# Two residual layer-normed graph layers: neighbour averaging, then graph-masked attention

A Trainium2 kernel in raw Bass, and a series of changes to it. Each change is traced through the code, then its result is given.

The first layer computes `x @ W0 + b0` in split high and low parts, turns `adj` chunk by chunk into a 0/1 matrix, transposes it on the tensor engine and accumulates the product in banks 0 to 3 of `ps`, while the evacuations sum the degrees. The result is divided by degree, added to `x` and layer-normed in `y`. The second layer prepares folded query-key weights, graph ids and values, then runs a 32-pass loop that forms one 128-row block of scores, applies softmax and the graph mask, multiplies by `v`, layer-norms and stores through `fin`. Tensors of the two layers share SBUF bytes through allocation stacks that are closed before the next is opened. Hand-written semaphores order the five engine queues, with `g_chain` ordering dependent vector instructions inside the loop.

## The reference

~~~python
import numpy as np
import jax
import jax.numpy as jnp
def _softmax(x, axis=-1):
    return jax.nn.softmax(x, axis=axis)
def _gelu(x):
    return jax.nn.gelu(x, approximate=True)
def _silu(x):
    return jax.nn.silu(x)
def _sigmoid(x):
    return jax.nn.sigmoid(x)
def _layernorm(x, axis=-1, eps=1e-05):
    m = jnp.mean(x, axis=axis, keepdims=True)
    v = jnp.var(x, axis=axis, keepdims=True)
    return (x - m) / jnp.sqrt(v + eps)
def _scatter_add(tgt, idx, src, axis=0):
    return tgt.at[idx].add(src)
def _segment_sum(src, seg, n):
    return jax.ops.segment_sum(src, seg, n)
kernel_name = 'mk_adj_resnorm_d2_adj_r2_02f29c'
def setup_inputs(seed: int=0):
    np.random.seed(seed)
    _w = jnp.asarray
    def _rec_inputs():
        import jax
        import jax.numpy as jnp
        _gk = jax.random.key(seed)
        x = -0.0002928 + 1 * jax.random.normal(jax.random.fold_in(_gk, 1), (4096, 256), jnp.float32)
        _a = jax.random.bernoulli(jax.random.fold_in(_gk, 2), 0.00390625, (4096, 4096))
        _a = jnp.logical_or(_a, jnp.swapaxes(_a, -1, -2))
        _a = jnp.logical_or(_a, jnp.eye(4096, dtype=bool))
        _af = _a.astype(jnp.float32)
        adj = _af
        return (x, adj)
    x, adj = _rec_inputs()
    def _L0_gnn_setup():
        import jax, jax.numpy as jnp
        import numpy as np
        N = 4096
        F_IN = 256
        F_OUT = 256
        DENSITY = 0.01
        key = jax.random.key(seed)
        k_x, k_adj, k_w, k_b = jax.random.split(key, 4)
        input_features = jax.random.normal(k_x, (N, F_IN), dtype=jnp.float32)
        adj = (jax.random.uniform(k_adj, (N, N)) < DENSITY).astype(jnp.float32)
        idx = jnp.arange(N)
        adj = adj.at[idx, idx].set(1.0)
        W = jax.random.normal(k_w, (F_IN, F_OUT), dtype=jnp.float32) / np.sqrt(F_IN)
        b = jax.random.normal(k_b, (F_OUT,), dtype=jnp.float32) * 0.01
        return {'input_features': input_features, 'adj': adj, 'W': W, 'b': b}
    _L0_gnn_all = _L0_gnn_setup()
    _L0_gnn_in = {k: v for k, v in _L0_gnn_all.items() if k in ('W', 'b')}
    del _L0_gnn_all
    def _L1_gnn_setup():
        import jax, jax.numpy as jnp
        import numpy as np
        N = 2048
        DIM_IN = 256
        DIM_Q = 256
        DIM_K = 256
        N_GRAPHS = 32
        key = jax.random.key(seed)
        ks = jax.random.split(key, 9)
        x = jax.random.normal(ks[0], (N, DIM_IN), dtype=jnp.float32)
        b = jax.random.normal(ks[1], (N, N), dtype=jnp.float32)
        edge_encoding = jax.random.normal(ks[2], (N, N), dtype=jnp.float32)
        ptr = jnp.arange(N_GRAPHS + 1, dtype=jnp.int64) * (N // N_GRAPHS)
        s_in = 1.0 / np.sqrt(DIM_IN)
        Wq = jax.random.normal(ks[3], (DIM_Q, DIM_IN), dtype=jnp.float32) * s_in
        bq = jnp.zeros((DIM_Q,), dtype=jnp.float32)
        Wk = jax.random.normal(ks[4], (DIM_K, DIM_IN), dtype=jnp.float32) * s_in
        bk = jnp.zeros((DIM_K,), dtype=jnp.float32)
        Wv = jax.random.normal(ks[5], (DIM_K, DIM_IN), dtype=jnp.float32) * s_in
        bv = jnp.zeros((DIM_K,), dtype=jnp.float32)
        return {'x': x, 'b': b, 'edge_encoding': edge_encoding, 'ptr': ptr, 'Wq': Wq, 'bq': bq, 'Wk': Wk, 'bk': bk, 'Wv': Wv, 'bv': bv}
    _L1_gnn_all = _L1_gnn_setup()
    _L1_gnn_in = {k: v for k, v in _L1_gnn_all.items() if k in ('ptr', 'Wq', 'bq', 'Wk', 'bk', 'Wv', 'bv')}
    del _L1_gnn_all
    return {'x': x, 'adj': adj, 'L0_gnn_W': _L0_gnn_in['W'], 'L0_gnn_b': _L0_gnn_in['b'], 'L1_gnn_ptr': _L1_gnn_in['ptr'], 'L1_gnn_Wq': _L1_gnn_in['Wq'], 'L1_gnn_bq': _L1_gnn_in['bq'], 'L1_gnn_Wk': _L1_gnn_in['Wk'], 'L1_gnn_bk': _L1_gnn_in['bk'], 'L1_gnn_Wv': _L1_gnn_in['Wv'], 'L1_gnn_bv': _L1_gnn_in['bv']}
def reference(x, adj, L0_gnn_W, L0_gnn_b, L1_gnn_ptr, L1_gnn_Wq, L1_gnn_bq, L1_gnn_Wk, L1_gnn_bk, L1_gnn_Wv, L1_gnn_bv):
    import jax
    import jax.numpy as jnp
    def _L0_gnn_ref(input_features, adj, W, b):
        import jax, jax.numpy as jnp
        import numpy as np
        N = 4096
        F_IN = 256
        F_OUT = 256
        DENSITY = 0.01
        A = (adj != 0).astype(input_features.dtype)
        hidden = input_features @ W + b
        deg = jnp.sum(A, axis=0)
        return A @ hidden / deg[:, None]
    def _L1_gnn_ref(x, b, edge_encoding, ptr, Wq, bq, Wk, bk, Wv, bv):
        import jax, jax.numpy as jnp
        import numpy as np
        N = 2048
        DIM_IN = 256
        DIM_Q = 256
        DIM_K = 256
        N_GRAPHS = 32
        n = x.shape[0]
        graph_id = jnp.searchsorted(ptr, jnp.arange(n), side='right') - 1
        mask = graph_id[:, None] == graph_id[None, :]
        query = x @ Wq.T + bq
        key = x @ Wk.T + bk
        value = x @ Wv.T + bv
        scale = 1.0 / jnp.sqrt(jnp.float32(query.shape[-1]))
        a = jnp.where(mask, query @ key.T * scale, 0.0)
        scores = (a + b + edge_encoding) * jnp.where(mask, 1.0, -1000000.0)
        softmax = jax.nn.softmax(scores, axis=-1) * mask
        return softmax @ value
    x = _layernorm(x + _L0_gnn_ref(x, adj, L0_gnn_W, L0_gnn_b), axis=-1)
    x = _layernorm(x + _L1_gnn_ref(x, adj, adj, L1_gnn_ptr, L1_gnn_Wq, L1_gnn_bq, L1_gnn_Wk, L1_gnn_bk, L1_gnn_Wv, L1_gnn_bv), axis=-1)
    return x
_drawn_inputs = setup_inputs
def setup_inputs(seed=0):
    import zlib
    import numpy as np
    out = dict(_drawn_inputs(seed))
    spreads = {'L1_gnn_bq': (0.0, 2.0), 'L1_gnn_bk': (0.0, 2.0), 'L1_gnn_bv': (0.0, 0.1)}
    factors = {'L0_gnn_b': 5.663}
    for name, (base, spread) in spreads.items():
        noise = np.random.default_rng([zlib.crc32(name.encode()), seed]).standard_normal(out[name].shape)
        drawn = base * np.exp(spread * noise) if base else spread * noise
        out[name] = jnp.asarray(drawn.astype(out[name].dtype))
    for name, factor in factors.items():
        out[name] = (out[name] * factor).astype(out[name].dtype)
    return out
~~~

## The kernel

This version passes the check below.

~~~python
import concourse.bass as bass
from concourse import mybir
from contextlib import ExitStack
def gnn_then_graph_attention(nc, x, adj, W0, b0, ptr, Wq, bq, Wk, bk, Wv, bv, out):
    F32, F32R, BF16, I32 = mybir.dt.float32, mybir.dt.float32r, mybir.dt.bfloat16, mybir.dt.int32
    ALU, ACT, AX = mybir.AluOpType, mybir.ActivationFunctionType, mybir.AxisListType
    P = 128
    N, F = x.shape
    NPTR = ptr.shape[0]
    KT = F // P
    RT = N // P
    ST = 8
    NS = RT // ST
    CW = 512
    NC = N // CW
    JT = CW // P
    SLOTS = 4
    SCALE = float(F) ** -0.5
    EPS = 1e-5
    MASKED = 1e30
    NEG = -1e6
    adj_chunks = adj.rearrange("(s t p) (c w) -> s c p t w", t=ST, p=P, w=CW)
    x_tiles = x.rearrange("(t p) f -> p t f", p=P)
    out_tiles = out.rearrange("(t p) f -> t p f", p=P)
    adj_rows = adj.rearrange("(t p) j -> t p j", p=P)
    ctx = ExitStack()
    with ctx:
        def sem(name):
            return ctx.enter_context(nc.semaphore(name))
        def tensors(stack):
            return lambda name, shape, dt: stack.enter_context(nc.sbuf_tensor(name, shape, dt))
        sb = tensors(ctx)
        y = sb("y", [P, RT, F], F32)
        ident = sb("ident", [P, P], F32)
        identb = sb("identb", [P, P], BF16)
        degp = sb("degp", [P, RT, NS], F32)
        deg = sb("deg", [P, RT], F32)
        rdeg = sb("rdeg", [P, RT], F32)
        zerob = sb("zerob", [P, CW], BF16)
        ps = ctx.enter_context(nc.psum_tensor("ps", [P, 8, 512], F32))
        layer1 = ExitStack()
        sb1 = tensors(layer1)
        hid = sb1("hid", [P, RT, 2 * F], F32R)
        adjb = sb1("adjb", [P, SLOTS, ST, CW], F32)
        anat = sb1("anat", [P, 2, ST, CW], BF16)
        at = sb1("at", [P, JT, ST * P], F32R)
        layer1.close()
        early = ExitStack()
        sbe = tensors(early)
        hid_ = sbe("hid_", [P, RT, 2 * F], F32R)
        adjb_ = sbe("adjb_", [P, SLOTS, ST, CW], F32)
        xT_hi = sbe("xT_hi", [P, 2, KT, 4 * P], F32R)
        xT_lo = sbe("xT_lo", [P, 2, KT, 4 * P], F32R)
        hsum = sbe("hsum", [P, 4, F], F32)
        w0f = sbe("w0f", [P, KT, F], F32)
        w0_hi = sbe("w0_hi", [P, KT, F], F32R)
        w0_lo = sbe("w0_lo", [P, KT, F], F32R)
        b0b = sbe("b0b", [P, F], F32)
        early.close()
        general = ExitStack()
        sbg = tensors(general)
        xT = sbg("xT", [P, KT, N], F32)
        v = sbg("v", [P, RT, F + 1], F32)
        gid_row = sbg("gid_row", [P, N], F32)
        gid_col = sbg("gid_col", [P, RT], F32)
        adjr = sbg("adjr", [P, N], F32)
        sc = sbg("sc", [P, N], F32)
        pT = sbg("pT", [P, RT, P], F32)
        tT = sbg("tT", [P, KT, P], F32)
        inside = sbg("inside", [P, CW], F32)
        same = sbg("same", [P, CW], F32)
        wqf = sbg("wqf", [P, KT, F], F32)
        wkf = sbg("wkf", [P, KT, F], F32)
        wvf = sbg("wvf", [P, KT, F], F32)
        gmat = sbg("gmat", [P, KT, F], F32)
        wvT = sbg("wvT", [P, KT, F + 1], F32)
        bqc = sbg("bqc", [P, KT], F32)
        bkc = sbg("bkc", [P, KT], F32)
        gvec = sbg("gvec", [P, KT], F32)
        bvb = sbg("bvb", [P, F + 1], F32)
        crow = sbg("crow", [P, RT], F32)
        ptri = sbg("ptri", [64, 1], I32)
        ptrf = sbg("ptrf", [64, 1], F32)
        iota = adjr[0:64, :].bitcast(I32)
        geq = sc[0:64, :]
        ones = sbg("ones", [P, P], F32)
        bkc2 = sbg("bkc2", [P, KT], F32)
        stat = sbg("stat", [P, 16], F32)
        res = sbg("res", [P, F], F32)
        fin = sbg("fin", [P, F], F32)
        bstat = sbg("bstat", [P, 6], F32)
        general.close()
        lnb = ExitStack()
        sbl = tensors(lnb)
        xre = sbl("xre", [P, RT, F], F32)
        bst = sbl("bst", [P, RT, 6], F32)
        lnt = sbl("lnt", [P, 6, RT], F32)
        lnb.close()
        ident_ready = sem("ident_ready")
        identb_ready = sem("identb_ready")
        ident_zeroed = sem("ident_zeroed")
        x_loaded = [sem(f"x_loaded{q}") for q in range(4)]
        w0_loaded = sem("w0_loaded")
        w0_hi_ready = sem("w0_hi_ready")
        w0_split = sem("w0_split")
        xt_done = sem("xt_done")
        xt_hi_ready = sem("xt_hi_ready")
        xt_lo_ready = sem("xt_lo_ready")
        hid_done = sem("hid_done")
        hsum_ready = sem("hsum_ready")
        hid_hi_ready = sem("hid_hi_ready")
        hid_lo_ready = sem("hid_lo_ready")
        slot_loaded = [sem(f"slot_loaded{q}") for q in range(SLOTS)]
        a_ready = sem("a_ready")
        a_used = sem("a_used")
        t_done = sem("t_done")
        at_ready = [sem(f"at_ready{j}") for j in range(JT)]
        mm_done = sem("mm_done")
        acc_free = sem("acc_free")
        y_raw = sem("y_raw")
        y_stats = sem("y_stats")
        xre_loaded = sem("xre_loaded")
        deg_ready = sem("deg_ready")
        ln = sem("ln")
        std_ready = sem("std_ready")
        xn_ready = sem("xn_ready")
        g_loaded = sem("g_loaded")
        g_ones = sem("g_ones")
        g_iota = sem("g_iota")
        g_ptrf = sem("g_ptrf")
        g_geq = sem("g_geq")
        g_bb = sem("g_bb")
        g_wps = sem("g_wps")
        g_wsb = sem("g_wsb")
        g_gid_ps = sem("g_gid_ps")
        g_gid = sem("g_gid")
        g_xt_ps = sem("g_xt_ps")
        g_xt = sem("g_xt")
        g_v_ps = sem("g_v_ps")
        g_v = sem("g_v")
        g_adj = sem("g_adj")
        g_t_ps = sem("g_t_ps")
        g_t = sem("g_t")
        g_s_ps = sem("g_s_ps")
        g_chain = sem("g_chain")
        g_max = sem("g_max")
        g_exp = sem("g_exp")
        g_p = sem("g_p")
        g_pt_ps = sem("g_pt_ps")
        g_pt = sem("g_pt")
        g_o_ps = sem("g_o_ps")
        g_var = sem("g_var")
        g_std = sem("g_std")
        g_fin = sem("g_fin")
        g_out = sem("g_out")
        block = ctx.enter_context(nc.Block())
        def hid_bank(g, q):
            return 4 + 2 * (g % 2) + q // 2, (q % 2) * F
        def column_chunk(s, n):
            if isinstance(s, int) and s >= 2:
                return n
            return (n + 2 * (s & 1)) & (NC - 1)
        @block.sync
        def _(sp):
            sp.dma_start(w0f[:], W0.rearrange("(k p) f -> p k f", p=P)).then_inc(w0_loaded, 16)
            sp.dma_start(b0b[:], b0[None, :].to_broadcast((P, F))).then_inc(w0_loaded, 16)
            for q in range(4):
                sp.dma_start(y[:, ST * q:ST * (q + 1), :], x_tiles[:, ST * q:ST * (q + 1), :]).then_inc(x_loaded[q], 16)
            for s in range(NS):
                for n in range(NC):
                    if NC * s + n >= SLOTS:
                        sp.wait_ge(a_ready, NC * s + n - SLOTS + 1)
                    sp.dma_start(adjb[:, n % SLOTS], adj_chunks[s, column_chunk(s, n)]).then_inc(slot_loaded[n % SLOTS], 16)
            sp.wait_ge(mm_done, JT * NC * NS)
            sp.dma_start(xre[:], x_tiles).then_inc(xre_loaded, 16)
            sp.wait_ge(xn_ready, RT)
            sp.dma_start(wqf[:], Wq.rearrange("(k p) f -> p k f", p=P)).then_inc(g_loaded, 16)
            sp.dma_start(wkf[:], Wk.rearrange("(k p) f -> p k f", p=P)).then_inc(g_loaded, 16)
            sp.dma_start(wvf[:], Wv.rearrange("(k p) f -> p k f", p=P)).then_inc(g_loaded, 16)
            with nc.allow_non_contiguous_dma("two short columns"):
                sp.dma_start(bqc[:], bq.rearrange("(k p) -> p k", p=P)).then_inc(g_loaded, 16)
                sp.dma_start(bkc[:], bk.rearrange("(k p) -> p k", p=P)).then_inc(g_loaded, 16)
            sp.dma_start(bvb[:, 0:F], bv[None, :].to_broadcast((P, F))).then_inc(g_loaded, 16)
            sp.dma_start(ptri[0:NPTR, :], ptr[:, None]).then_inc(g_loaded, 16)
            with sp.Fori(0, RT) as i:
                sp.wait_ge(g_max, i + 1)
                sp.dma_start(adjr[:], adj_rows[i]).then_inc(g_adj, 16)
                sp.wait_ge(g_fin, i + 2)
                sp.dma_start(out_tiles[i], fin[:]).then_inc(g_out, 16)
                sp.wait_ge(g_out, 16 * i + 16)
                sp.wait_ge(g_loaded, 16 * 7)
        @block.gpsimd
        def _(pool):
            nc.gpsimd.memset(ident[:], 0.0).then_inc(ident_zeroed, 1)
            nc.gpsimd.memset(zerob[:], 0.0).then_inc(ident_zeroed, 1)
            pool.wait_ge(ident_zeroed, 2)
            nc.gpsimd.affine_select(out=ident[:], in_=ident[:], compare_op=ALU.not_equal, fill=1.0, base=0,
                                    pattern=[[-1, P]], channel_multiplier=1).then_inc(ident_ready, 1)
            pool.wait_ge(xn_ready, RT)
            nc.gpsimd.memset(ones[:], 1.0).then_inc(g_ones, 1)
            nc.gpsimd.iota(iota[0:NPTR, :], pattern=[[1, N]], base=0, channel_multiplier=0).then_inc(g_iota, 1)
        @block.tensor
        def _(pe):
            pe.wait_ge(ident_ready, 1)
            def transpose_x(g):
                if g % 2 == 0:
                    pe.wait_ge(x_loaded[g // 2], 16)
                if g >= 2:
                    pe.wait_ge(xt_lo_ready, 2 * (g - 1))
                for k in range(KT):
                    for q in range(4):
                        last = nc.tensor.transpose(ps[:, 2 * (g % 2) + k, q * P:(q + 1) * P],
                                                   y[:, 4 * g + q, k * P:(k + 1) * P], ident[:])
                    last.then_inc(xt_done, 1)
            def hidden(g):
                if g == 0:
                    pe.wait_ge(w0_split, 2)
                pe.wait_ge(xt_lo_ready, 2 * (g + 1))
                if g >= 2:
                    pe.wait_ge(hsum_ready, 4 * (g - 1))
                for q in range(4):
                    bank, col = hid_bank(g, q)
                    passes = [(xT, w, k) for xT, w in ((xT_hi, w0_hi), (xT_hi, w0_lo), (xT_lo, w0_hi)) for k in range(KT)]
                    for i, (xt, w, k) in enumerate(passes):
                        last = nc.tensor.matmul(ps[:, bank, col:col + F], xt[:, g % 2, k, q * P:(q + 1) * P], w[:, k, :],
                                                start=(i == 0), stop=(i == len(passes) - 1))
                    last.then_inc(hid_done, 1)
            transpose_x(0)
            for g in range(RT // 4):
                if g + 1 < RT // 4:
                    transpose_x(g + 1)
                hidden(g)
            pe.wait_ge(identb_ready, 1)
            pe.wait_ge(hsum_ready, RT)
            pe.wait_ge(hid_lo_ready, RT)
            def transposes(k, par, j):
                pe.wait_ge(a_ready, k + 1)
                for t in range(ST):
                    last = nc.tensor.transpose(ps[:, 4 + j, :].bitcast(BF16)[:, t * P:(t + 1) * P],
                                               anat[:, par, t, j * P:(j + 1) * P], identb[:])
                last.then_inc(t_done, 1)
            def products(k, c, j):
                pe.wait_ge(at_ready[j], k + 1)
                for t in range(ST):
                    for half in range(2):
                        last = nc.tensor.matmul(ps[:, t // 2, (t % 2) * F:(t % 2 + 1) * F],
                                                at[:, j, t * P:(t + 1) * P],
                                                hid[:, JT * c + j, half * F:(half + 1) * F],
                                                start=False, stop=False, skip_group_check=True)
                last.then_inc(mm_done, 1)
            def clear_sums():
                for b in range(4):
                    nc.tensor.matmul(ps[:, b, :], identb[:], zerob[:], start=True, stop=True, skip_group_check=True)
            def chunk(s, n, par, ahead=True):
                for j in range(JT):
                    products(NC * s + n, column_chunk(s, n), j)
                    if ahead:
                        transposes(NC * s + n + 1, 1 - par, j)
            for j in range(JT):
                transposes(0, 0, j)
            clear_sums()
            with pe.Fori(0, NS - 1) as s:
                with pe.Fori(0, NC, 2) as n:
                    chunk(s, n, 0)
                    chunk(s, n + 1, 1)
                pe.wait_ge(acc_free, 4 * (s + 1))
                clear_sums()
            with pe.Fori(0, NC - 2, 2) as n:
                chunk(NS - 1, n, 0)
                chunk(NS - 1, n + 1, 1)
            chunk(NS - 1, NC - 2, 0)
            chunk(NS - 1, NC - 1, 1, ahead=False)
            pe.wait_ge(xn_ready, RT)
            pe.wait_ge(g_loaded, 16 * 7)
            pe.wait_ge(g_ones, 1)
            pe.wait_ge(g_bb, 1)
            pe.wait_ge(acc_free, 4 * NS)
            for m in range(KT):
                for k in range(KT):
                    nc.tensor.matmul(ps[:, m, 0:F], wqf[:, k, m * P:(m + 1) * P], wkf[:, k, :],
                                     start=(k == 0), stop=(k == KT - 1))
                for k in range(KT):
                    nc.tensor.transpose(ps[:, 2 + m, k * P:(k + 1) * P], wvf[:, k, m * P:(m + 1) * P], ident[:])
                for col, w, b in ((m, wkf, bqc), (2 + m, wqf, bkc)):
                    for k in range(KT):
                        nc.tensor.matmul(ps[:, 4, col:col + 1], w[:, k, m * P:(m + 1) * P], b[:, k:k + 1],
                                         start=(k == 0), stop=(k == KT - 1))
            for k in range(KT):
                last = nc.tensor.matmul(ps[:, 4, 4:5], ones[:], bkc2[:, k:k + 1], start=(k == 0), stop=(k == KT - 1))
            last.then_inc(g_wps, 1)
            pe.wait_ge(g_geq, 1)
            for t in range(RT):
                last = nc.tensor.matmul(ps[:, 5, t:t + 1], geq[0:NPTR, t * P:(t + 1) * P], ones[0:NPTR, 0:1],
                                        start=True, stop=True)
            last.then_inc(g_gid_ps, 1)
            for c in range(NC):
                pe.wait_ge(g_gid, c + 1)
                nc.tensor.matmul(ps[:, 6, :], ones[0:NPTR, :], geq[0:NPTR, c * CW:(c + 1) * CW],
                                 start=True, stop=True).then_inc(g_gid_ps, 1)
            for g in range(RT // 4):
                for k in range(KT):
                    if g >= 1:
                        pe.wait_ge(g_xt, 2 * (g - 1) + k + 1)
                    else:
                        pe.wait_ge(g_wsb, 1)
                    for q in range(4):
                        last = nc.tensor.transpose(ps[:, k, q * P:(q + 1) * P], y[:, 4 * g + q, k * P:(k + 1) * P], ident[:])
                    last.then_inc(g_xt_ps, 1)
            pe.wait_ge(g_xt, 2 * (RT // 4))
            for t in range(RT):
                if t >= 2:
                    pe.wait_ge(g_v, t - 1)
                for k in range(KT):
                    last = nc.tensor.matmul(ps[:, 2 + t % 2, 0:F + 1], xT[:, k, t * P:(t + 1) * P], wvT[:, k, :],
                                            start=(k == 0), stop=(k == KT - 1))
                last.then_inc(g_v_ps, 1)
            pe.wait_ge(g_v, RT)
            with pe.Fori(0, RT) as i:
                pe.wait_ge(g_fin, i + 1)
                for m in range(KT):
                    for k in range(KT):
                        last = nc.tensor.matmul(ps[:, 0, m * P:(m + 1) * P], gmat[:, k, m * P:(m + 1) * P],
                                                xT[:, k, bass.ts(i, P)], start=(k == 0), stop=(k == KT - 1))
                last.then_inc(g_t_ps, 1)
                pe.wait_ge(g_t, i + 1)
                for c in range(NC):
                    for k in range(KT):
                        last = nc.tensor.matmul(ps[:, c, :], tT[:, k, :], xT[:, k, c * CW:(c + 1) * CW],
                                                start=(k == 0), stop=(k == KT - 1))
                    last.then_inc(g_s_ps, 1)
                pe.wait_ge(g_p, i + 1)
                for c in range(NC):
                    for q in range(JT):
                        j = JT * c + q
                        last = nc.tensor.transpose(ps[:, c, q * P:(q + 1) * P], sc[:, j * P:(j + 1) * P], ident[:])
                    last.then_inc(g_pt_ps, 1)
                pe.wait_ge(g_pt, NC * i + NC)
                for j in range(RT):
                    last = nc.tensor.matmul(ps[:, 0, 0:F], pT[:, j, :], v[:, j, 0:F], start=(j == 0), stop=(j == RT - 1))
                last.then_inc(g_o_ps, 1)
        @block.scalar
        def _(act):
            act.wait_ge(w0_loaded, 32)
            nc.scalar.copy(w0_hi[:], w0f[:]).then_inc(w0_split, 1)
            act.wait_ge(ident_ready, 1)
            nc.scalar.copy(identb[:], ident[:]).then_inc(identb_ready, 1)
            def xt_hi(g):
                for k in range(KT):
                    act.wait_ge(xt_done, 2 * g + k + 1)
                    if g >= 2:
                        act.wait_ge(hid_done, 4 * (g - 1))
                    nc.scalar.copy(xT_hi[:, g % 2, k, :], ps[:, 2 * (g % 2) + k, :]).then_inc(xt_hi_ready, 1)
            xt_hi(0)
            for g in range(RT // 4):
                if g + 1 < RT // 4:
                    xt_hi(g + 1)
                for q in range(4):
                    t = 4 * g + q
                    act.wait_ge(hsum_ready, t + 1)
                    nc.scalar.copy(hid[:, t, 0:F], hsum[:, q, :]).then_inc(hid_hi_ready, 1)
            def evacuate(s, n, j):
                k = NC * s + n
                act.wait_ge(t_done, JT * k + j + 1)
                if not (isinstance(k, int) and k == 0):
                    act.wait_ge(mm_done, JT * (k - 1) + j + 1)
                c = column_chunk(s, n)
                nc.scalar.activation(at[:, j, :], ps[:, 4 + j, :].bitcast(BF16), ACT.Copy,
                                     accum_out=degp[:, JT * c + j, s:s + 1]).then_inc(at_ready[j], 1)
            def take_sums(s):
                act.wait_ge(mm_done, JT * NC * (s + 1))
                for b in (0, 2):
                    nc.scalar.copy(y[:, ST * s + 2 * b:ST * s + 2 * b + 2, :],
                                   ps[:, b, :].rearrange("p (t f) -> p t f", f=F)).then_inc(acc_free, 1)
            act.wait_ge(hid_done, RT)
            for s in range(NS):
                for n in range(NC):
                    for j in range(JT - 1):
                        evacuate(s, n, j)
                    if s >= 1 and n == 0:
                        take_sums(s - 1)
            take_sums(NS - 1)
            act.wait_ge(ln, 3)
            nc.scalar.activation(lnt[:, 3, :], lnt[:, 2, :], ACT.Sqrt).then_inc(std_ready, 1)
            act.wait_ge(g_wps, 1)
            for m in range(KT):
                act.wait_ge(xn_ready, RT)
                nc.scalar.mul(gmat[:, m, :], ps[:, m, 0:F], SCALE)
                nc.scalar.copy(wvT[:, m, 0:F], ps[:, 2 + m, 0:F])
            nc.scalar.mul(gvec[:], ps[:, 4, 0:KT], SCALE)
            nc.scalar.mul(wvT[:, :, F], ps[:, 4, 2:2 + KT], SCALE)
            nc.scalar.mul(bvb[:, F:F + 1], ps[:, 4, 4:5], SCALE).then_inc(g_wsb, 1)
            for g in range(RT // 4):
                for k in range(KT):
                    act.wait_ge(g_xt_ps, 2 * g + k + 1)
                    nc.scalar.copy(xT[:, k, g * CW:(g + 1) * CW], ps[:, k, :]).then_inc(g_xt, 1)
            with act.Fori(0, RT) as i:
                act.wait_ge(g_t_ps, i + 1)
                for m in range(KT):
                    last = nc.scalar.activation(tT[:, m, :], ps[:, 0, m * P:(m + 1) * P], ACT.Identity, bias=gvec[:, m:m + 1])
                last.then_inc(g_t, 1)
                act.wait_ge(g_max, i + 2)
                nc.scalar.activation(sc[:], sc[:], ACT.Exp, bias=stat[:, 0:1], accum_out=stat[:, 1:2]).then_inc(g_exp, 1)
                for c in range(NC):
                    act.wait_ge(g_pt_ps, NC * i + c + 1)
                    nc.scalar.copy(pT[:, JT * c:JT * (c + 1), :], ps[:, c, :].rearrange("p (t w) -> p t w", w=P)).then_inc(g_pt, 1)
                act.wait_ge(g_var, i + 1)
                nc.scalar.activation(stat[:, 5:6], stat[:, 4:5], ACT.Sqrt).then_inc(g_std, 1)
        @block.vector
        def _(dve):
            dve.wait_ge(w0_split, 1)
            nc.vector.tensor_tensor(w0_lo[:], w0f[:], w0_hi[:].bitcast(F32), ALU.subtract).then_inc(w0_split, 1)
            def xt_lo(g):
                for k in range(KT):
                    dve.wait_ge(xt_hi_ready, 2 * g + k + 1)
                    if g >= 2:
                        dve.wait_ge(hid_done, 4 * (g - 1))
                    nc.vector.tensor_tensor(xT_lo[:, g % 2, k, :], ps[:, 2 * (g % 2) + k, :],
                                            xT_hi[:, g % 2, k, :].bitcast(F32), ALU.subtract).then_inc(xt_lo_ready, 1)
            xt_lo(0)
            for g in range(RT // 4):
                if g + 1 < RT // 4:
                    xt_lo(g + 1)
                for q in range(4):
                    t = 4 * g + q
                    bank, col = hid_bank(g, q)
                    dve.wait_ge(hid_done, 4 * g + q // 2 * 2 + 2)
                    if g >= 1:
                        dve.wait_ge(hid_lo_ready, t - 3)
                    last = nc.vector.tensor_tensor(hsum[:, q, :], ps[:, bank, col:col + F], b0b[:], ALU.add)
                    last.then_inc(hsum_ready, 1)
                for q in range(4):
                    t = 4 * g + q
                    dve.wait_ge(hid_hi_ready, t + 1)
                    nc.vector.tensor_tensor(hid[:, t, F:2 * F], hsum[:, q, :], hid[:, t, 0:F].bitcast(F32),
                                            ALU.subtract).then_inc(hid_lo_ready, 1)
            def make_a(s, n):
                k = NC * s + n
                dve.wait_ge(slot_loaded[n % SLOTS], 16 * (k // SLOTS + 1))
                if k >= 2:
                    dve.wait_ge(t_done, JT * (k - 1))
                nc.vector.tensor_scalar(anat[:, n % 2], adjb[:, n % SLOTS], 0.0, None, ALU.not_equal).then_inc(a_ready, 1)
            def evacuate(s, n):
                k, j = NC * s + n, JT - 1
                dve.wait_ge(t_done, JT * k + j + 1)
                if k >= 1:
                    dve.wait_ge(mm_done, JT * (k - 1) + j + 1)
                c = column_chunk(s, n)
                nc.vector.tensor_scalar(at[:, j, :], ps[:, 4 + j, :].bitcast(BF16), 1.0, None, ALU.mult, ALU.add,
                                        accum_out=degp[:, JT * c + j, s:s + 1]).then_inc(at_ready[j], 1)
            def take_sums(s):
                dve.wait_ge(mm_done, JT * NC * (s + 1))
                for b in (1, 3):
                    nc.vector.tensor_copy(y[:, ST * s + 2 * b:ST * s + 2 * b + 2, :],
                                          ps[:, b, :].rearrange("p (t f) -> p t f", f=F)).then_inc(acc_free, 1)
            dve.wait_ge(hid_done, RT)
            for s in range(NS):
                for n in range(NC):
                    k = NC * s + n
                    if k >= 2:
                        evacuate((k - 2) // NC, (k - 2) % NC)
                    if s >= 1 and n == 2:
                        take_sums(s - 1)
                    make_a(s, n)
            evacuate(NS - 1, NC - 2)
            evacuate(NS - 1, NC - 1)
            take_sums(NS - 1)
            for j in range(JT):
                dve.wait_ge(at_ready[j], NC * NS)
            dve.wait_ge(acc_free, 4 * NS)
            nc.vector.reduce_sum(deg[:], degp[:], AX.X).then_inc(deg_ready, 1)
            dve.wait_ge(deg_ready, 1)
            nc.vector.reciprocal(rdeg[:], deg[:]).then_inc(deg_ready, 1)
            dve.wait_ge(deg_ready, 2)
            dve.wait_ge(xre_loaded, 16)
            with dve.Fori(0, RT) as t:
                nc.vector.scalar_tensor_tensor(y[:, t, :], y[:, t, :], rdeg[:, bass.ds(t, 1)], xre[:, t, :],
                                               ALU.mult, ALU.add).then_inc(y_raw, 1)
                dve.wait_ge(y_raw, t + 1)
                nc.vector.bn_stats(bst[:, t, :], y[:, t, :]).then_inc(y_stats, 1)
            dve.wait_ge(y_stats, RT)
            d, m2, var, sd, mean, rs = (lnt[:, q, :] for q in range(6))
            nc.vector.tensor_tensor(d, bst[:, :, 1], bst[:, :, 4], ALU.subtract)
            nc.vector.tensor_tensor(m2, bst[:, :, 2], bst[:, :, 5], ALU.add)
            nc.vector.tensor_tensor(mean, bst[:, :, 1], bst[:, :, 4], ALU.add).then_inc(ln, 1)
            dve.wait_ge(ln, 1)
            nc.vector.tensor_scalar(m2, m2, 1.0 / F, EPS, ALU.mult, ALU.add)
            nc.vector.tensor_scalar(mean, mean, 0.5, None, ALU.mult)
            nc.vector.scalar_tensor_tensor(d, d, 0.25, d, ALU.mult, ALU.mult).then_inc(ln, 1)
            dve.wait_ge(ln, 2)
            nc.vector.tensor_tensor(var, d, m2, ALU.add).then_inc(ln, 1)
            dve.wait_ge(std_ready, 1)
            nc.vector.reciprocal(rs, sd).then_inc(ln, 1)
            dve.wait_ge(ln, 4)
            nc.vector.tensor_tensor(rs, rs, var, ALU.mult).then_inc(ln, 1)
            dve.wait_ge(ln, 5)
            nc.vector.tensor_tensor(rs, rs, sd, ALU.add).then_inc(ln, 1)
            dve.wait_ge(ln, 6)
            nc.vector.tensor_scalar(rs, rs, 0.5, None, ALU.mult).then_inc(ln, 1)
            dve.wait_ge(ln, 7)
            nc.vector.reciprocal(rs, rs).then_inc(ln, 1)
            dve.wait_ge(ln, 8)
            with dve.Fori(0, RT) as t:
                nc.vector.tensor_scalar(y[:, t, :], y[:, t, :], lnt[:, 4, bass.ds(t, 1)], lnt[:, 5, bass.ds(t, 1)],
                                        ALU.subtract, ALU.mult).then_inc(xn_ready, 1)
            dve.wait_ge(g_loaded, 16 * 7)
            dve.wait_ge(xn_ready, RT)
            nc.vector.tensor_tensor(bkc2[:], bqc[:], bkc[:], ALU.mult).then_inc(g_bb, 1)
            nc.vector.tensor_copy(ptrf[0:NPTR, :], ptri[0:NPTR, :]).then_inc(g_ptrf, 1)
            dve.wait_ge(g_ptrf, 1)
            dve.wait_ge(g_iota, 1)
            nc.vector.tensor_scalar(geq[0:NPTR, :], iota[0:NPTR, :], ptrf[0:NPTR, 0:1], None, ALU.is_ge).then_inc(g_geq, 1)
            dve.wait_ge(g_gid_ps, 1)
            nc.vector.tensor_copy(gid_col[:], ps[:, 5, 0:RT]).then_inc(g_gid, 1)
            for c in range(NC):
                dve.wait_ge(g_gid_ps, c + 2)
                nc.vector.tensor_copy(gid_row[:, c * CW:(c + 1) * CW], ps[:, 6, :]).then_inc(g_gid, 1)
            dve.wait_ge(g_wsb, 1)
            for t in range(RT):
                dve.wait_ge(g_v_ps, t + 1)
                nc.vector.tensor_tensor(v[:, t, :], ps[:, 2 + t % 2, 0:F + 1], bvb[:], ALU.add).then_inc(g_v, 1)
            dve.wait_ge(g_gid, NC + 1)
            dve.wait_ge(g_v, RT)
            nc.vector.tensor_copy(crow[:], v[:, :, F]).then_inc(g_chain, 1)
            dve.wait_ge(g_chain, 1)
            nc.vector.memset(stat[:], 0.0).then_inc(g_max, 1)
            nc.vector.memset(fin[:], 0.0).then_inc(g_fin, 1)
            LINKS = 3 * NC + 8
            with dve.Fori(0, RT) as i:
                links = [0]
                def link(ins):
                    links[0] += 1
                    ins.then_inc(g_chain, 1)
                    dve.wait_ge(g_chain, i * LINKS + (links[0] + 1))
                    dve.wait_ge(g_geq, 1)
                gid_i, c_i = gid_col[:, bass.ds(i, 1)], crow[:, bass.ds(i, 1)]
                dve.wait_ge(g_adj, 16 * i + 16)
                for c in range(NC):
                    cols = slice(c * CW, (c + 1) * CW)
                    dve.wait_ge(g_s_ps, NC * i + c + 1)
                    link(nc.vector.scalar_tensor_tensor(inside[:], ps[:, c, :], c_i, adjr[:, cols], ALU.add, ALU.add))
                    nc.vector.tensor_scalar(sc[:, cols], adjr[:, cols], 2 * NEG, None, ALU.mult)
                    nc.vector.tensor_scalar(same[:], gid_row[:, cols], gid_i, None, ALU.is_equal)
                    link(nc.vector.tensor_tensor(inside[:], inside[:], adjr[:, cols], ALU.add))
                    link(nc.vector.copy_predicated(sc[:, cols], same[:].bitcast(I32), inside[:]))
                nc.vector.tensor_reduce(stat[:, 0:1], sc[:], AX.X, ALU.max, negate=True).then_inc(g_max, 1)
                dve.wait_ge(g_exp, i + 1)
                nc.vector.scalar_tensor_tensor(sc[:], gid_row[:], gid_i, sc[:], ALU.is_equal, ALU.mult).then_inc(g_p, 1)
                link(nc.vector.reciprocal(stat[:, 3:4], stat[:, 1:2]))
                dve.wait_ge(g_o_ps, i + 1)
                link(nc.vector.scalar_tensor_tensor(res[:], ps[:, 0, 0:F], stat[:, 3:4], y[:, i, :], ALU.mult, ALU.add))
                link(nc.vector.bn_stats(bstat[:], res[:]))
                link(nc.vector.bn_aggr(stat[:, 6:8], bstat[:]))
                nc.vector.tensor_scalar(stat[:, 4:5], stat[:, 7:8], EPS, None, ALU.add).then_inc(g_var, 1)
                dve.wait_ge(g_std, i + 1)
                link(nc.vector.reciprocal(stat[:, 9:10], stat[:, 5:6]))
                link(nc.vector.scalar_tensor_tensor(stat[:, 9:10], stat[:, 9:10], stat[:, 4:5], stat[:, 5:6], ALU.mult, ALU.add))
                link(nc.vector.tensor_scalar(stat[:, 9:10], stat[:, 9:10], 0.5, None, ALU.mult))
                link(nc.vector.reciprocal(stat[:, 10:11], stat[:, 9:10]))
                nc.vector.tensor_scalar(fin[:], res[:], stat[:, 6:7], stat[:, 10:11], ALU.subtract, ALU.mult).then_inc(g_fin, 1)
                assert links[0] == LINKS, links
def kernel(x, adj, L0_gnn_W, L0_gnn_b, L1_gnn_ptr, L1_gnn_Wq, L1_gnn_bq, L1_gnn_Wk, L1_gnn_bk, L1_gnn_Wv, L1_gnn_bv):
    import numpy as np
    import concourse.bacc as bacc
    from concourse.bass_utils import run_bass_kernel_spmd
    nc = bacc.Bacc("TRN2", target_bir_lowering=False, num_devices=1)
    arrays, args = {}, []
    for name, a in dict(x=x, adj=adj, W0=L0_gnn_W, b0=L0_gnn_b, ptr=L1_gnn_ptr, Wq=L1_gnn_Wq, bq=L1_gnn_bq,
                        Wk=L1_gnn_Wk, bk=L1_gnn_bk, Wv=L1_gnn_Wv, bv=L1_gnn_bv).items():
        a = np.ascontiguousarray(a)
        arrays[f"in_{name}"] = a
        args.append(nc.dram_tensor(f"in_{name}", a.shape, mybir.dt.from_np(a.dtype), kind="ExternalInput").ap())
    out = nc.dram_tensor("out", tuple(x.shape), mybir.dt.float32, kind="ExternalOutput").ap()
    gnn_then_graph_attention(nc, *args, out)
    r = run_bass_kernel_spmd(nc, [arrays], core_ids=[0])
    return r.results[0]["out"]
~~~

## The check

Each version is built for the chip and then run in the instruction-level simulator with its race detector on. The run must end, and the outputs must be finite and agree with the reference within bounds. A version can fail by a data race (a PSUM bank conflict among them), a semaphore race, a deadlock, NaN or inf, wrong values, a read of memory that it has not written, or a refusal by the build. The simulator fills memory that was never written with NaN and refuses most reads of bytes that still belong to an earlier tile.

## Change 1, to the kernel above

~~~diff
--- before.py
+++ after.py
@@ -188,7 +188,6 @@
                 sp.wait_ge(g_fin, i + 2)
                 sp.dma_start(out_tiles[i], fin[:]).then_inc(g_out, 16)
                 sp.wait_ge(g_out, 16 * i + 16)
-                sp.wait_ge(g_loaded, 16 * 7)
         @block.gpsimd
         def _(pool):
             nc.gpsimd.memset(ident[:], 0.0).then_inc(ident_zeroed, 1)
~~~

The change drops the wait for `g_loaded` that closes each pass of the sync engine's output loop, leaving the wait on `g_out` as the last instruction there. Two things are to be checked: whether every reader of the tensors loaded under `g_loaded` waits for them itself, and whether the vector engine's next write to `fin` comes only after the store of `fin` has completed.

`g_loaded` is raised by seven loads, those of `wqf`, `wkf`, `wvf`, `bqc`, `bkc`, `bvb[:, 0:F]` and `ptri`, which makes 7 × 16 = 112. The tensor engine executes `pe.wait_ge(g_loaded, 16 * 7)` ahead of its first matmul on `wqf`. The vector engine executes `dve.wait_ge(g_loaded, 16 * 7)` ahead of `bkc2`, `ptrf` and the additions of `bvb`. The scalar engine writes only column `F` of `bvb`, outside the loaded columns. Both reading engines therefore hold their own wait for all 112.

`fin` is stored in pass i after `sp.wait_ge(g_fin, i + 2)`: the memset gives 1 and each pass adds 1. The store brings `g_out` to 16i + 16, and `sp.wait_ge(g_out, 16 * i + 16)` holds the sync queue until that full count. Only then does pass i + 1 issue its `adjr` load, which brings `g_adj` to 16i + 32. The vector engine opens pass i + 1 by waiting for that value and writes `fin` at the end of the pass. The write follows the completed store.

Verdict: it passes the check.

Result: the version passed the check.

## Change 2, to the kernel above

~~~diff
--- before.py
+++ after.py
@@ -531,7 +531,6 @@
                     links[0] += 1
                     ins.then_inc(g_chain, 1)
                     dve.wait_ge(g_chain, i * LINKS + (links[0] + 1))
-                    dve.wait_ge(g_geq, 1)
                 gid_i, c_i = gid_col[:, bass.ds(i, 1)], crow[:, bass.ds(i, 1)]
                 dve.wait_ge(g_adj, 16 * i + 16)
                 for c in range(NC):
~~~

The change removes the wait on `g_geq` from `link`, so each linked vector instruction is followed by the wait on `g_chain` alone. Two things are to be checked: whether `copy_predicated` and `bn_aggr` read `same`, `inside` and `bstat` only after their writers have finished, and whether the loop's first writes to `sc` follow the tensor engine's last reads of `geq`.

Per chunk the vector queue holds the first `inside` sum, the write of `sc[:, cols]`, the write of `same`, the second `inside` sum and `copy_predicated`. `g_chain` is 1 from the `crow` copy and grows by `LINKS` = 3 × 8 + 8 = 32 per pass, so link n of pass i is complete exactly at 32i + n + 1, the value `link` waits for. The Trainium skill, page "VectorE: DVE Perf Modes", states that a read after a write on this engine is made safe by a semaphore. `sc` and `same` have the second sum in between and the wait on it. `inside` and `bstat` are results of linked instructions. Those reads are ordered.

`geq` is `sc[0:64, :]`. The tensor engine reads it in 32 matmuls that end in one increment of `g_gid_ps`, then in 8 that add one each, to 9. Matmuls complete in program order. `dve.wait_ge(g_gid_ps, c + 2)` asks for 9 at c = 7, before the loop, so every write of `sc` there follows the last read of `geq`.

Verdict: it passes the check.

Result: the version passed the check.

## Change 3, on top of change 1

~~~diff
--- before.py
+++ after.py
@@ -84,6 +84,7 @@
         iota = adjr[0:64, :].bitcast(I32)
         geq = sc[0:64, :]
         ones = sbg("ones", [P, P], F32)
+        settled = sbg("settled", [P, 1], F32)
         bkc2 = sbg("bkc2", [P, KT], F32)
         stat = sbg("stat", [P, 16], F32)
         res = sbg("res", [P, F], F32)
@@ -530,7 +531,6 @@
                     links[0] += 1
                     ins.then_inc(g_chain, 1)
                     dve.wait_ge(g_chain, i * LINKS + (links[0] + 1))
-                    dve.wait_ge(g_geq, 1)
                 gid_i, c_i = gid_col[:, bass.ds(i, 1)], crow[:, bass.ds(i, 1)]
                 dve.wait_ge(g_adj, 16 * i + 16)
                 for c in range(NC):
@@ -540,6 +540,7 @@
                     nc.vector.tensor_scalar(sc[:, cols], adjr[:, cols], 2 * NEG, None, ALU.mult)
                     nc.vector.tensor_scalar(same[:], gid_row[:, cols], gid_i, None, ALU.is_equal)
                     link(nc.vector.tensor_tensor(inside[:], inside[:], adjr[:, cols], ALU.add))
+                    nc.vector.memset(settled[:], 0.0)
                     link(nc.vector.copy_predicated(sc[:, cols], same[:].bitcast(I32), inside[:]))
                 nc.vector.tensor_reduce(stat[:, 0:1], sc[:], AX.X, ALU.max, negate=True).then_inc(g_max, 1)
                 dve.wait_ge(g_exp, i + 1)
@@ -548,6 +549,7 @@
                 dve.wait_ge(g_o_ps, i + 1)
                 link(nc.vector.scalar_tensor_tensor(res[:], ps[:, 0, 0:F], stat[:, 3:4], y[:, i, :], ALU.mult, ALU.add))
                 link(nc.vector.bn_stats(bstat[:], res[:]))
+                nc.vector.memset(settled[:], 0.0)
                 link(nc.vector.bn_aggr(stat[:, 6:8], bstat[:]))
                 nc.vector.tensor_scalar(stat[:, 4:5], stat[:, 7:8], EPS, None, ALU.add).then_inc(g_var, 1)
                 dve.wait_ge(g_std, i + 1)
~~~

The change removes the wait on `g_geq` from `link` and puts a memset of a new one-column buffer, `settled`, before `copy_predicated` and before `bn_aggr`. Two things are to be checked: whether `same`, `sc`, `inside` and `bstat` are complete when those two instructions read them, and whether the repeated writes to `settled`, which raise no semaphore, are ordered among themselves.

The writes of `sc[:, cols]` and `same` stand ahead of the second `inside` sum on the vector queue. That sum goes through `link`, so the queue waits for its `g_chain` count before the memset of `settled` and `copy_predicated`. The queue is strict FIFO, and a read after a write on this engine is safe with a semaphore wait that covers the write; for both earlier writes the sum and the wait on it stand in between. `bn_stats` is linked too, so `bstat` is complete before the second memset and `bn_aggr`. The dropped wait held nothing: the tensor engine passes `pe.wait_ge(g_geq, 1)` before it raises `g_gid_ps`, and the vector engine waits for `g_gid_ps` to reach 9 before the loop.

`settled` takes 8 + 1 = 9 memsets per pass. Each is followed by a linked instruction, `copy_predicated` or `bn_aggr`, which comes after the memset on the strict FIFO queue, and the wait on that link stands before the next memset. The nine writes are thus ordered one after another. The memsets bypass `link`, so `assert links[0] == LINKS, links` still counts 32.

Verdict: it passes the check.

Result: the version passed the check.

## Change 4, to the kernel above

~~~diff
--- before.py
+++ after.py
@@ -81,8 +81,8 @@
         crow = sbg("crow", [P, RT], F32)
         ptri = sbg("ptri", [64, 1], I32)
         ptrf = sbg("ptrf", [64, 1], F32)
-        iota = adjr[0:64, :].bitcast(I32)
-        geq = sc[0:64, :]
+        iota = sbg("iota", [64, N], I32)
+        geq = sbg("geq", [64, N], F32)
         ones = sbg("ones", [P, P], F32)
         bkc2 = sbg("bkc2", [P, KT], F32)
         stat = sbg("stat", [P, 16], F32)
~~~

The change gives `iota` and `geq` SBUF tensors of their own instead of views of `adjr` and `sc`. Two things are to be checked: whether the tensors of `general`, together with those that stay allocated throughout, fit in a partition's usable SBUF, and whether every tensor whose address moves is first written only after the earlier users of those bytes have finished.

The tensors that stay allocated, `y` to `zerob`, take 35,328 bytes per partition: 32,768 for `y` and 2,560 for the rest. Within `general`, `xT` takes 32,768, `v` 32 × 257 × 4 = 32,896, `gid_row`, `adjr`, `sc` and `pT` 16,384 each, and the other tensors up to `ptrf` 16,684, which makes 147,884. A [64, N] tensor of 4-byte elements reserves its 16,384 bytes on every partition, so `iota` brings `general` to 164,268 and the total to 199,596.

The Trainium skill, page "SBUF — State Buffer", gives 224 KiB per partition less 16 KiB for DMA descriptors, which is 212,992 bytes. That leaves about 13,000 for `geq`, which needs 16,384. The allocation does not fit, even before padding.

`ones` and `iota` are written after `pool.wait_ge(xn_ready, RT)`, and the vector engine's `bkc2`, `stat` and `fin` after `dve.wait_ge(xn_ready, RT)`. Both come after `mm_done` has reached 128, the last use of `at`. That order holds, but the build stops earlier, at `geq = sbg("geq", [64, N], F32)`.

Verdict: the build refuses it.

Result: the version was refused by the build.

~~~text
AssertionError: ran out of SBUF while allocating tensor geq (dt.float32[64, 4096]); need 16384B, have 13056B (base=216288, top=229344)
  line 573, in kernel: gnn_then_graph_attention(nc, *args, out)
  line 85, in gnn_then_graph_attention: geq = sbg("geq", [64, N], F32)
  line 31, in <lambda>: return lambda name, shape, dt: stack.enter_context(nc.sbuf_tensor(name, shape, dt))
~~~

## Change 5, on top of change 3

~~~diff
--- before.py
+++ after.py
@@ -153,6 +153,7 @@
         g_var = sem("g_var")
         g_std = sem("g_std")
         g_fin = sem("g_fin")
+        g_stored = sem("g_stored")
         g_out = sem("g_out")
         block = ctx.enter_context(nc.Block())
         def hid_bank(g, q):
@@ -189,6 +190,7 @@
                 sp.wait_ge(g_fin, i + 2)
                 sp.dma_start(out_tiles[i], fin[:]).then_inc(g_out, 16)
                 sp.wait_ge(g_out, 16 * i + 16)
+                sp.sem_inc(g_stored, 1)
         @block.gpsimd
         def _(pool):
             nc.gpsimd.memset(ident[:], 0.0).then_inc(ident_zeroed, 1)
@@ -423,7 +425,7 @@
                 for q in range(4):
                     t = 4 * g + q
                     bank, col = hid_bank(g, q)
-                    dve.wait_ge(hid_done, 4 * g + q // 2 * 2 + 2)
+                    dve.wait_ge(hid_done, t + 1)
                     if g >= 1:
                         dve.wait_ge(hid_lo_ready, t - 3)
                     last = nc.vector.tensor_tensor(hsum[:, q, :], ps[:, bank, col:col + F], b0b[:], ALU.add)
~~~

The change adds a per-pass increment of a new semaphore, `g_stored`, and lets the vector engine start each `hsum` addition once `hid_done` reaches `t + 1`. Two things are to be checked: whether no matmul of `hidden` writes the `ps` bank that the vector engine is reading, and whether the store of `fin` completes before `fin` is written again.

`hid_bank(g, q)` returns bank `4 + 2 * (g % 2) + q // 2` and column `(q % 2) * F`. For g = 0, q = 0 uses bank 4, columns 0 to 255, and q = 1 uses bank 4, columns 256 to 511. In `hidden(0)` the tensor engine issues six matmuls for q = 0, the last of which raises `hid_done` to 1, and goes straight on to the six for q = 1; its `hsum_ready` wait applies only from g = 2.

The vector engine now waits for `t + 1`, which is 1 at t = 0, and reads `ps[:, 4, 0:256]` for `hsum[:, 0, :]`. The q = 1 matmuls raise `hid_done` to 2 only at their end, so nothing orders them against that read. Columns differ, but the bank and all four quadrants are the same. The Trainium skill, page "PSUM — Partial Sum Buffer", says that two engines there at once collide, even on disjoint columns, and that the read returns wrong data.

The store of `fin` keeps its `g_out` wait ahead of the next `adjr` load, so that place holds. The race is on bank 4.

Verdict: it fails with a data race.

Result: the version failed with a data race.

~~~text
PsumBankConflict: PSUM bank conflict (core 0): DVE READ(ps) and the earlier PE WRITE(ps) both use PSUM bank 4, partitions 0-31, and nothing orders them: the earlier instruction is PE instruction #28 and engine DVE is only synchronized with PE instructions through #22. Two engines may not access one 2048-byte PSUM bank within the same 32-partition quadrant at the same time, reads included and whether or not their bytes overlap (here partitions 0-127 on PE and 0-127 on DVE): the bank is one single-ported RAM per partition and the hardware does not arbitrate. On trn2 the NEFF runs to completion and NRT reports TRAINIUM_NC_ERROR_TYPE_PSUM_COLLISION (NRT_EXEC_COMPLETED_WITH_ERR, code 1004), a colliding read can return corrupted data and a colliding Activation or DVE write is mostly dropped; measured for every pairing of a PE write, an Activation read or write and a DVE read or write in one block, clean across quadrants and across banks. Order the two with a semaphore wait, or put them on different banks. (neuron-cc's scheduler fences such pairs, in a pass concourse does not run; Tile serializes the accesses to each PSUM bank.)
[cut]
~~~

## Change 6, on top of change 2

~~~diff
--- before.py
+++ after.py
@@ -60,7 +60,7 @@
         general = ExitStack()
         sbg = tensors(general)
         xT = sbg("xT", [P, KT, N], F32)
-        v = sbg("v", [P, RT, F + 1], F32)
+        v = sbg("v", [P, RT, F], F32)
         gid_row = sbg("gid_row", [P, N], F32)
         gid_col = sbg("gid_col", [P, RT], F32)
         adjr = sbg("adjr", [P, N], F32)
@@ -81,8 +81,8 @@
         crow = sbg("crow", [P, RT], F32)
         ptri = sbg("ptri", [64, 1], I32)
         ptrf = sbg("ptrf", [64, 1], F32)
-        iota = adjr[0:64, :].bitcast(I32)
-        geq = sc[0:64, :]
+        iota = sbg("iota", [64, N], I32)
+        geq = sbg("geq", [64, N], F32)
         ones = sbg("ones", [P, P], F32)
         bkc2 = sbg("bkc2", [P, KT], F32)
         stat = sbg("stat", [P, 16], F32)
@@ -188,7 +188,6 @@
                 sp.wait_ge(g_fin, i + 2)
                 sp.dma_start(out_tiles[i], fin[:]).then_inc(g_out, 16)
                 sp.wait_ge(g_out, 16 * i + 16)
-                sp.wait_ge(g_loaded, 16 * 7)
         @block.gpsimd
         def _(pool):
             nc.gpsimd.memset(ident[:], 0.0).then_inc(ident_zeroed, 1)
~~~

The change narrows `v` to `F` columns, gives `iota` and `geq` their own SBUF tensors, and drops the `g_loaded` wait from the sync engine's output loop. Two things are to be checked: whether the tensors of `general` and those allocated throughout fit in usable SBUF, and whether `v` holds every column that the `bvb` addition writes and the copy into `crow` reads.

The permanent tensors `y` to `zerob` take 35,328 bytes per partition. In `general`, `xT` takes 32,768 and the narrowed `v` takes 32 × 256 × 4 = 32,768, only 128 fewer than with `F + 1` columns. `gid_row`, `adjr`, `sc` and `pT` take 65,536 together, and the rest up to `ptrf` 16,684. With `iota` at 16,384, `general` stands at 164,140 and the total at 199,468.

A partition has 224 KiB, of which 16 KiB hold DMA descriptors, so about 208 KiB are usable. `geq` asks for 4096 × 4 = 16,384, reserved on every partition although it has 64 rows, and about 13,000 remain. It does not fit.

`nc.vector.tensor_tensor(v[:, t, :], ps[:, 2 + t % 2, 0:F + 1], bvb[:], ALU.add)` pairs a 256-column output with 257-column inputs, and `v[:, :, F]` in the `crow` copy names column 256 of a tensor whose last is 255. That is a second fault. It lies in the vector engine's program, which is built after all `sbg` calls, so the build already stops at the allocation of `geq`.

Verdict: the build refuses it.

Result: the version was refused by the build.

~~~text
AssertionError: ran out of SBUF while allocating tensor geq (dt.float32[64, 4096]); need 16384B, have 13184B (base=216160, top=229344)
  line 571, in kernel: gnn_then_graph_attention(nc, *args, out)
  line 85, in gnn_then_graph_attention: geq = sbg("geq", [64, N], F32)
  line 31, in <lambda>: return lambda name, shape, dt: stack.enter_context(nc.sbuf_tensor(name, shape, dt))
~~~
